# A change to a kernel

A Trainium2 kernel in raw Bass. Each change is traced through the code before it is run; then its result is given, and at the end why.

## The inputs

The reference program's inputs, by name, type and shape:

~~~text
L0_attn_x: float32 [8, 1024, 256]
L0_attn_Mq: float32 [256, 512]
L0_attn_Mk: float32 [256, 512]
L0_attn_Mv: float32 [256, 256]
L0_ffn_w_gate: float32 [704, 256]
L0_ffn_w_up: float32 [704, 256]
L0_ffn_w_down: float32 [256, 704]
L1_attn_w_qkv: float32 [256, 768]
L1_attn_b_qkv: float32 [768]
L1_attn_g_q: float32 [16]
L1_attn_be_q: float32 [16]
L1_attn_g_k: float32 [16]
L1_attn_be_k: float32 [16]
L1_attn_w_proj: float32 [256, 256]
L1_attn_b_proj: float32 [256]
L1_ffn_W: float32 [256, 256]
L1_ffn_b: float32 [256]
L1_ffn_R: float32 [8, 256]
L1_ffn_A: float32 [8, 16, 256]
L1_ffn_B: float32 [8, 256, 16]
~~~

## The kernel

This version passes the check below. Parts that the changes do not touch are left out, as marked.

~~~python
from collections import namedtuple
from contextlib import ExitStack
import numpy as np
import concourse.bass as bass
from concourse import mybir
F32 = mybir.dt.float32
F16 = mybir.dt.float16
I32 = mybir.dt.int32
U32 = mybir.dt.uint32
ALU = mybir.AluOpType
ACT = mybir.ActivationFunctionType
AXX = mybir.AxisListType.X
NB = 8
# ... lines 14 to 28 left out
    at = [[place, k, g] for k, g in enumerate(lanes) for place in [next(g, None)] if place is not None]
# ... lines 30 to 36 left out
def build(nc, a, out):
    with ExitStack() as ctx:
        def sb(name, shape, dt=F32):
            return ctx.enter_context(nc.sbuf_tensor(name, shape, dt))
        def sem(name):
            return ctx.enter_context(nc.semaphore(name))
# ... lines 43 to 47 left out
        wd = sb("wd", [128, 2, 6, 256], F16)
# ... lines 49 to 86 left out
        tqe = [ua((34 + 4 * i) * K, [1024]) for i in range(2)]
        EA3 = sb("EA3", [128, 1024])
        EA = [*(ua((34 + 4 * i) * K, [1024]) for i in range(3)), EA3[:, :]]
        EB = [ub(2 * K * i, [512]) for i in range(8)]
        oTb = ub(16 * K, [1024])
        qop = ub(20 * K, [4, 1024], F16)
        kop = ub(36 * K, [4, 1024], F16)
        xhm, xhh = ub(20 * K, [8, 256]), ub(4 * K, [8, 256])
        tqn = [[ub(at * K + 4 * K * i, [1024]) for i in range(3)] for at in (0, 20)]
        hilo = [ub((12 + 4 * i) * K, [2048], F16).rearrange("p (w l g n) -> p w l g n", w=2, l=2, g=2) for i in range(2)]
        x2_ = [ub(44 * K, [NT, D])] * (NB - 1) + [x[(NB - 1) % 2][:, :, :]]
        xhm_ = [xhm] * NB
        xhm_[NB - 2] = xhm_[NB - 1] = ua(46 * K, [8, 256])
        ght = ub(32 * K, [2, 1024], F16)
        h_, th, hq, hT, hlh = ([[v(at + n * i, [size], dt) for i in range(k)] for v in (ub, ua)] for at, n, k, size, dt in (
            (0, 3072, 2, 768, F32), (6144, 2816, 2, FI, F32), (11776, 2816, 3, FI, F32), (20 * K, 3 * K, 2, 1536, F16),
            (26 * K, 3 * K, 2, 1536, F16)))
        hlh[1] = [ua(42 * K, [1536], F16), EA3[:, 0:768].bitcast(F16)]
        hT = [[v.rearrange("p (n c) -> p n c", c=128) for v in w] for w in hT]
        hlh = [[v.rearrange("p (l n) -> p l n", l=2) for v in w] for w in hlh]
        xhe = x[(NB - 2) % 2][:, :, :]
        qke, sqe = ([ua((8 * i + at) * K, [1024]) for i in range(4)] for at in (0, 4))
        nve, nye, nwe = ([ua(42 * K + 512 * (3 * i + n), [128]) for i in range(2)] for n in range(3))
        tqw = [ub(2816 * i, [FI]) for i in range(8)]
        scw = [[ub(48 * K + 512 * i + 176 * n, [44]) for n in range(2)] for i in range(2)]
        amw = sb("amw", [128, 44])
        raw = {"mq": ub(24 * K, [2, 512]), "mk": ub(28 * K, [2, 512]), "mv": ub(32 * K, [2, 256])}
        xhb = sb("xhb", [128, NT * D])
        xhb_flat = xhb[:, :]
        hlb = xhb_flat.bitcast(F16).rearrange("p (t l n) -> p t l n", t=8, l=2)
        hla = [hlb] * (NB - 1) + [ua(34 * K, [4096], F16).rearrange("p (t l n) -> p t l n", t=8, l=2)]
        tqa = [xhb_flat[:, 1024 * i:1024 * i + 1024] for i in range(2)]
        gates, hid = xhb_flat[:, 0:512], xhb_flat[:, 1024:2048]
        at_ = sb("at_", [128, 2, 256])
        at_flat = at_[:].rearrange("p k n -> p (k n)")
        raw["qkv"] = xhb_flat[:, 0:1536].rearrange("p (k n) -> p k n", k=2)
        raw["proj"] = xhb_flat[:, 1536:2048].rearrange("p (k n) -> p k n", k=2)
        xT0 = sb("xT0", [128, NT, 2, 2, 128], F16)
        xT1 = sb("xT1", [128, NT, 2, 2, 128], F16)
        xT2 = sb("xT2", [128, NT, 2, 2, 128], F16)
        ops_end = [v.rearrange("p (h n) -> p h n", h=4) for v in (
            xhe.rearrange("p t d -> p (t d)").bitcast(F16), xT2[:].rearrange("p t l k c -> p (t l k c)"))]
        hie = [*hilo, *(v.rearrange("p t l k c -> p (t l k c)").rearrange("p (w l g n) -> p w l g n", w=2, l=2, g=2)
                        for v in (xT0[:, 0:4], xT0[:, 4:8]))]
        vaug = sb("vaug", [128, NT, 16, 17])
        oTa = sb("oTa", [128, 256])
        nmaxa = sb("nmaxa", [128, 32])
        nmaxb = sb("nmaxb", [128, 32])
        zz = sb("zz", [128, 8])
        rz = sb("rz", [128, 8])
        LN = "0FHM"
        st, ag, var, rstd = ({s: sb(f"{n}{s}", sh_) for s in "0FHM"} for n, sh_ in (
            ("st", [128, NT, 6]), ("ag", [128, NT, 2]), ("var", [128, NT]), ("rstd", [128, NT])))
        scx, sch = ([sb(f"{n}{i}", [128, 64]) for n in ("am", "sc", "rs")] for i in "xh")
        small = sb("small", [128, 512])
        nm16 = sb("nm16", [32, 2, 128], F16)
        idx = sb("idx", [128, NT, 8], U32)
        pS = ctx.enter_context(nc.psum_tensor("pS", [128, 2048], F32))
        pV = ctx.enter_context(nc.psum_tensor("pV", [128, 512], F32))
        pR = ctx.enter_context(nc.psum_tensor("pR", [128, 1536], F32))
        scr = nc.dram_tensor("scr", [2, 2, 2, 256, 1024], F16, kind="Internal").ap()
        between = nc.dram_tensor("between", [2, 1024, 256], F32, kind="Internal").ap()
        r_full = [sem(f"r_full{k}") for k in range(3)]
        r_mid = [sem(f"r_mid{k}") for k in range(3)]
        r_free = [sem(f"r_free{k}") for k in range(3)]
        s0_in, max0_in, e0_in, rz_in, vs_in, pv0_in = (sem(n) for n in ("s0", "max0", "e0", "rz", "vs", "pv0"))
        o0_in = sem("o0")
        fill0 = [sem(f"fill0_{i}") for i in range(2)]
# ... lines 155 to 161 stand in the diff
        rstd_in = {s: sem(f"rstd{s}") for s in LN}
        xh_in = {s: sem(f"xh{s}") for s in LN}
        hi_in = {s: sem(f"hi{s}") for s in "0HM"}
        hl_in = {s: sem(f"hl{s}") for s in "0FAHM"}
        tr_in = {s: [sem(f"tr{s}{i}") for i in range(2)] for s in "0FAHM"}
        qx_in, qh_in, hz_in, hlh_in = sem("qx"), sem("qh"), sem("hz"), sem("hlh")
        trh_in = [sem(f"trh{i}") for i in range(2)]
        aT_in = sem("aT")
        sq_in, hs_in, hn_in, hi1_in, lo1_in = (sem(n) for n in ("sq", "hs", "hn", "hi1", "lo1"))
        nr_in = [sem(f"nr{i}") for i in range(2)]
        hmd_in, hmp_in = sem("hmd"), sem("hmp")
        spill = [sem(f"spill{i}") for i in range(2)]
        lg_in, gate_in, ex_in, gh_in, xb1_in, xb2_in = (sem(n) for n in ("lg", "gate", "ex", "gh", "xb1", "xb2"))
        x_in = [sem(f"x_in{i}") for i in range(2)]
        stored = [sem(f"stored{i}") for i in range(2)]
        back_in, out_in = sem("back"), sem("out")
        raw0_in, raw1_in, const_in, m_in, w_hi, w_in, ws_in, wq_in, mean_in, fin = (
            sem(n) for n in ("raw0", "raw1", "const", "m_in", "w_hi", "w_in", "ws", "wq", "mean", "fin"))
        wrow = [sem(f"wrow{i}") for i in range(2)]
        gbrow, half_in = sem("gbrow"), sem("half_pow")
        ring = {}
        def bank(u):
            return pR[:, 512 * u.bank:512 * u.bank + 512]
        def r2(w):
            return w.rearrange("(k p) n -> p k n", p=128)
        def rows(v):
            return v.rearrange("(a n) -> a n", a=1).to_broadcast([128, v.shape[0]])
        def tiles_of(v):
            return v.rearrange("(t p) d -> p t d", p=128)
        def parts(v, k, at):
            return v[:, 0, k, at], v[:, 1, k, at]
        def columns_of(xT, k, t):
            return xT[:, t, 0, k, :], xT[:, t, 1, k, :]
        def columns_of_pair(xT, k, tp):
            return xT[:, 2 * tp:2 * tp + 2, 0, k, :], xT[:, 2 * tp:2 * tp + 2, 1, k, :]
        def half_of(v, hf):
            h = v[:, 4 * hf:4 * hf + 4]
            return h.rearrange("p t l n -> p (t l n)") if len(v.shape) == 4 else h.rearrange("p t l k c -> p (t l k) c")
        jobs = []
        for s_, name in enumerate(("L0_ffn_w_gate", "L0_ffn_w_up")):
            for n0 in range(0, FI, 128):
                rn = min(128, FI - n0)
                jobs.append((a[name], n0, rn, 256, s_))
        for n0 in (0, 128):
            jobs.append((a["L0_ffn_w_down"], n0, 128, FI, None))
        def job_to(n, k, w):
            _, n0, rn, _, s_ = jobs[n]
            return wd[0:w, :, k, n0:n0 + 128] if s_ is None else wgu[:, :, k, s_, n0:n0 + rn]
        P_AT = (2.1, 3.5, 6.5, 8.5)
        R_AT = (19.0, 21.6, 25.2, 27.0)
        def project_at(pair, n):
            return 16 * (pair - 1) + (0.0, 0, -1)[pair - 1] + 3.5 * n
        def qkv_at(t):
            return 11 + 9 * (t // 2) + 4 * (t % 2)
        def qkv_end(t):
            return .9 * t - .5
        def sums_end(tp):
            return qkv_end(2 * tp + 1) + 1.5
        def turn_end(tp):
            return 8 + 2 * tp + 2 * (tp // 2)
        def newton(e, done, v, y, w):
            e.tensor_scalar(v, v, 1.0 / 16, EPS, ALU.mult, ALU.add).then_inc(done, 1)
            e.wait_ge(done, 1)
            e.tensor_scalar(y.bitcast(I32), v.bitcast(I32), -0.5, float(0x5F3759DF), ALU.mult, ALU.add).then_inc(done, 1)
            for r in range(3):
                e.wait_ge(done, 2 + 4 * r)
                e.tensor_tensor(w, y, y, ALU.mult).then_inc(done, 1)
                e.wait_ge(done, 3 + 4 * r)
                e.tensor_tensor(w, w, v, ALU.mult).then_inc(done, 1)
                e.wait_ge(done, 4 + 4 * r)
                e.tensor_scalar(w, w, -0.5, 1.5, ALU.mult, ALU.add).then_inc(done, 1)
                e.wait_ge(done, 5 + 4 * r)
                e.tensor_tensor(y, w, y, ALU.mult).then_inc(done, 1)
        def by_norm(e, tp, t):
            v = qke[tp][:, 512 * t:512 * t + 512].rearrange("p (g d) -> p g d", d=16)
            at = 64 * (tp % 2) + 32 * t
            e.wait_ge(nr_in[tp // 2], 14)
            return e.tensor_tensor(v, v, nye[tp // 2][:, at:at + 32].unsqueeze(2).to_broadcast([128, 32, 16]), ALU.mult)
        def sums_at(tp):
            return 17.2 + 9 * tp
        def ffn_at(t):
            return .5 + 6.75 * t
        def ln_at(b, p):
            return 0.71 * p - 7.8 if b == 1 else p
        def v0_at(b, tp):
            return ln_at(b, 34.3 + 2.2 * tp) if b else 57 + tp
        def attn0_at(b, p):
            return -30 + p * 94 / 64 if b == 1 and p < 64 else p
        def fin_at(n):
            return -23.0 + 0.9 * n if n < 20 else 3.3 + .8 * (n - 20)
        def second(b, lane):
            if b == NB - 2:
                return [placed(lambda p: at_step(p, (66.5, 75.5, 79.5, 83.5, 89.5, 96, 103)), lane(b))]
            if b == NB - 1:
                return [placed(lambda p: at_step(p, (-26, -21, -18, -13.5, -11, -7.5, 2)), lane(b, 0)), placed(.5, lane(b, 1))]
            return [lane(b)]
        def at_step(p, to):
            of = (0, 10, 17.7, 19.5, 30, 39, 62)
            n = max(i for i in range(6) if p >= of[i])
            return to[n] + (p - of[n]) * (to[n + 1] - to[n]) / (of[n + 1] - of[n])
        def tiles_in(hf):
            return range(NT) if hf is None else range(4 * hf, 4 * hf + 4)
        def pairs_in(hf):
            return range(4) if hf is None else range(2 * hf, 2 * hf + 2)
        def group_at(b, k):
            return (k // 2, k % 2) if b + 1 < NB else (k % 4, k // 4)
        def group_step(b, hg):
            return 16 * hg if b + 1 < NB else 8 * hg
# ... lines 270 to 276 stand in the diff
            return [xT1[:, 4:8, l, k, :] for l in range(2)]
        def last_rows(tp):
            return [xT1[:, 2 * tp:2 * tp + 2, l, :, :] for l in range(2)]
        def by_tiles(v):
            return v.rearrange("p (t c) -> p t c", t=4)
        def by_pairs(v):
            return v.rearrange("p (t k c) -> p t k c", t=2, k=2)
        def first(b, lane):
            return placed(lambda p: attn0_at(b, p), lane(b))
        def phases(lanes_x, lanes_y):
            weave(*(placed(129.5 * i + at, lane) for i in range(-1, NB + 1) for at, lanes in ((0, lanes_x), (65.5, lanes_y))
                    for lane in lanes(i)))
        def head_at(hg, h):
            return 64 * (h % 2), 2 * (hg % 2) + h // 2
# ... lines 291 to 297 stand in the diff
        def gate_at(b, hf):
            return 26 * b + 18 * (hf or 0)
        block = ctx.enter_context(nc.Block())
        @block.tensor
        def _(e):
            reg = e.alloc_register("flag_pe")
            used, count, mids = 0, [0, 0, 0], [0, 0, 0]
            def take(key, two=True):
                nonlocal used
                k = used % 3
                used += 1
                count[k] += 1
                mids[k] += two
                u = ring[key] = Use(k, count[k], mids[k])
                if u.n > 1:
                    e.wait_ge(r_free[k], u.n - 1)
                return u
            def freed(key):
                u = ring[key]
                e.wait_ge(r_free[u.bank], u.n)
            def by_columns(dst, w, m, start, stop):
                for j in range(0, 128, 32):
                    i = e.matmul(dst[j:j + 32], w[:, j:j + 32], m, start=start, stop=stop)
                return i
            def mm3(dst, w, m, start=True, stop=True):
                by_columns(dst, w[0], m[0], start, False)
                by_columns(dst, w[0], m[1], False, False)
                return by_columns(dst, w[1], m[0], False, stop)
            def transpose(dst, src):
                n = src.shape[0]
                return e.matmul(dst, src, ident[0:n, 0:n], is_transpose=True)
            def project(b, pair, w, jp, place):
                for h in range(2):
                    for k in range(2):
                        yield place
                        if h == k == 0:
                            u = take(("qk0", b, pair, w, jp))
                            e.wait_ge(tr_in["0"][pair // 2], 16 * (b + 1))
                            if b == 1 and pair == 0:
                                e.wait_ge(tr_in["F"][1], 16)
                        i = mm3(bank(u)[:, 256 * h:256 * h + 256],
                                parts((mq, mk)[w], k, slice(128 * (jp + h), 128 * (jp + h) + 128)),
                                columns_of_pair(xT0, k, pair), start=(k == 0), stop=(k == 1))
                i.then_inc(r_full[u.bank], 1)
            def ln0(b):
                if b == 0:
                    yield 20
                    e.wait_ge(const_in, 14)
                    e.wait_ge(m_in, 3)
                for n, (w, jp) in enumerate(((0, 0), (0, 2), (1, 0), (1, 2))):
                    yield from project(b, 0, w, jp, ln_at(b, 43.4 + 4 * n))
            def ln0_values(b):
                for tp in range(4):
                    for t in range(2):
                        for k in range(2):
                            yield v0_at(b, tp)
                            if t == k == 0:
                                u = take(("v0", b, tp), two=False)
                                e.wait_ge(tr_in["0"][tp // 2], 16 * (b + 1))
                            i = mm3(bank(u)[:, 256 * t:256 * t + 256], columns_of(xT0, k, 2 * tp + t),
                                    parts(mv, k, slice(0, 256)), start=(k == 0), stop=(k == 1))
                    i.then_inc(r_full[u.bank], 1)
            def projections(b):
                for pair in range(1, 4):
                    for n, (w, jp) in enumerate(((0, 0), (0, 2), (1, 0), (1, 2))):
                        yield from project(b, pair, w, jp, project_at(pair, n) + .3)
            def attn0(b):
                for n in range(69):
                    yield n
                    if n < 64:
# ... lines 368 to 371 left out
                        if n > 1 or b == 1:
                            e.wait_ge(e0_in, 64 * b + n - 1)
                        elif b > 1:
                            e.wait_ge(e1_in, 256 * (b - 1) - 2 * (1 - n))
                        o = 128 * (g % 4)
                        for w_, qq in ((0, qa), (1, qb)):
                            for jh in range(2):
                                at = 1024 * (n % 2) + 512 * jh
                                i = by_columns(pS[:, at:at + 512], ka[:, c, o:o + 128],
                                               qq[:, 4 * jh:4 * jh + 4, o:o + 128], w_ == 0, w_ == 1)
                        i.then_inc(s0_in, 1)
                    if 3 < n < 68 and n % 8 == 4:
                        yield n + .1
                        values0(b, n - 4)
                    yield n + .8
                    if 2 < n < 67 and n % 8 != 3:
                        values0(b, n - 3)
            def outputs0(b):
                for g in range(8):
                    yield 8 * g + 12.2
                    u = take(("o0T", b, g), two=False)
                    e.wait_ge(o0_in, 8 * b + g + 1)
                    for k in range(2):
                        i = transpose(bank(u)[:, 128 * k:128 * k + 128], oTa[:, 128 * k:128 * k + 128])
                    i.then_inc(r_full[u.bank], 1)
            def values0(b, n):
                g, c = n // 8, n % 8
                if c == 0 and (b or g):
                    if g or b < 2:
                        e.wait_ge(o0_in, 8 * b + g)
                    else:
                        e.wait_ge(o1_in, 8 * (b - 1))
                e.wait_ge(vs_in, 64 * b + n + 1)
                for jg in range(2):
                    for jl in range(4):
                        j = 4 * jg + jl
                        i = e.matmul(pV[32 * jl:32 * jl + 32, 128 * jg:128 * jg + 128], vs[n % 4][:, j, :],
                                     EA[n % 4][:, 128 * j:128 * j + 128], start=(c == 0 and jg == 0), stop=(c == 7),
                                     skip_group_check=True)
                i.then_inc(pv0_in, 1)
            def ffn(b):
                def gate_up(t, hv, s_, place):
                    for k in range(2):
                        yield place
                        if k == 0:
                            u = take(("gu", b, t, hv, s_), two=(s_ == 0))
                            e.wait_ge(tr_in["F"][t // 4], 16 * (b + 1))
                        i = mm3(bank(u)[:, 0:FH], columns_of(xT1, k, t),
                                [wgu[:, l, k, s_, FH * hv:FH * hv + FH] for l in range(2)], start=(k == 0), stop=(k == 1))
                    i.then_inc(r_full[u.bank], 1)
                for t in range(NT + 1):
                    s = ffn_at(t)
                    if t < NT:
                        if b == 0 and t == 0:
                            yield s
                            freed(("w", len(jobs) - 1, 640))
                        for n in range(4):
                            yield from gate_up(t, n // 2, n % 2, s + 1.1 * n + .1)
                    if t:
                        for k in range(6):
                            yield s + 4.5 + 1.1 * (k // 3)
                            if k == 0:
                                u = take(("dn", b, t - 1), two=False)
                                e.wait_ge(trh_in[(t - 1) % 2], 16 * (4 * b + (t - 1) // 2 + 1))
                            i = mm3(bank(u)[:, 0:256], [hT[b > 0][(t - 1) % 2][:, 6 * l + k, :] for l in range(2)],
                                    parts(wd, k, slice(0, 256)), start=(k == 0), stop=(k == 5))
                        i.then_inc(r_full[u.bank], 1)
# ... lines 439 to 444 stand in the diff
                    e.wait_ge(ones_in, 2)
                if k == 0:
                    e.wait_ge(fin, 1)
                    e.reg_load(reg, flag[0:1, 0:1])
                with e.If_cmp(reg, 0, "IS_NE"):
                    if b + 1 == NB and hg < 2:
                        e.wait_ge(keys_late, 96)
                        e.wait_ge(fill1_late[hg], 96)
                    if hg or b + 1 == NB:
                        e.wait_ge(e1_in, 256 * b + 4 * group_step(b, hg))
                    else:
                        e.wait_ge(e0_in, 64 * (b + 2))
                    for n, h in enumerate((0, 2, 1, 3)):
                        row, o = head_at(hg, h)
                        for qc in range(8):
                            if n or qc:
                                e.wait_ge(gmax, 32 * k + 8 * n + qc)
                            for kh in range(2):
                                i = e.matmul(pS[:, 512 * kh:512 * kh + 512], q[row:row + 48, o, 128 * qc:128 * qc + 128],
                                             kk_[row:row + 48, o, 512 * kh:512 * kh + 512])
                            i.then_inc(gsm, 1)
                    e.wait_ge(gmax, 32 * k + 32)
                    transpose(pS[0:32, 0:128], nmaxb[:, :]).then_inc(gT, 1)
                    e.wait_ge(mrow, 64 * (k + 1))
                with e.Else():
                    e.sem_inc(gsm, 32)
                    e.sem_inc(gT, 1)
            def attn1(b):
                for n in range(67):
                    (hg, qh), c = group_at(b, n // 8), n % 8
                    if n < 64:
                        q, kk_ = operands(b, hg)
                        if n == group_step(b, hg):
                            yield n - .1
                            general(b, hg)
                        yield n
                        if b + 1 == NB and n == 4:
                            e.wait_ge(keys_late, 96)
                        if b + 1 == NB and n in (32, 40):
                            e.wait_ge(fill1_late[hg], 96)
                        for hl in range(4):
                            if n or b + 1 == NB:
                                e.wait_ge(e1_in, 256 * b + 4 * (n - 1) + hl + 1)
                            else:
                                e.wait_ge(e0_in, 64 * (b + 2) - (hl < 2))
                            row, o = head_at(hg, hl)
                            e.matmul(pS[:, 512 * hl:512 * hl + 512], kk_[row:row + 50, o, 128 * c:128 * c + 128],
                                     q[row:row + 50, o, 512 * qh:512 * qh + 512]).then_inc(s1_in, 1)
                    yield n + .6
                    if 0 < n < 65:
                        values1(b, n - 1)
            def outputs_end():
                for k in range(2):
                    yield (56.3, 66.9)[k]
                    u = take(("aT", k))
                    o = ring["oT", NB - 1, 5 + 2 * k]
                    e.wait_ge(r_free[o.bank], o.n)
                    for t in range(4):
                        i = transpose(bank(u)[:, 128 * t:128 * t + 128], at_flat[:, 128 * t:128 * t + 128])
                    i.then_inc(r_full[u.bank], 1)
            def outputs1(b):
                for k in range(8):
                    yield 8 * k + 10.2
                    u = take(("oT", b, k), two=False)
                    e.wait_ge(o1_in, 8 * b + k + 1)
                    for t in range(4):
                        i = transpose(bank(u)[:, 128 * t:128 * t + 128], oTb[:, 512 * (k % 2) + 128 * t:512 * (k % 2) + 128 * t + 128])
                    i.then_inc(r_full[u.bank], 1)
            def values1(b, n):
# ... lines 514 to 520 left out
                elif c == 0:
# ... lines 522 to 630 left out
            def prep_bias():
# ... lines 632 to 634 left out
                for k in range(2):
                    i = e.matmul(bank(u)[:, 0:256], bval[:, k:k + 1].to_broadcast([128, 128]), raw["proj"][:, k, :],
# ... lines 637 to 673 left out
        def _(e):
# ... lines 675 to 686 left out
            def ln0(b):
                if b == 0:
# ... lines 689 to 700 left out
                    for c, name in enumerate(("g_q", "be_q", "g_k", "be_k")):
                        e.dma_start(gb[:, c:c + 1], a["L1_attn_" + name].rearrange("(a n) -> a n", a=1).to_broadcast([8, 16])).then_inc(raw1_in, 16)
# ... lines 703 to 893 left out
        def _(e):
# ... lines 895 to 920 left out
            def quant(done, n0, src, dst, n, tmp, scales, scale=1.0, free=(), shared=False):
# ... lines 922 to 925 left out
                wide = lambda v: v[:, 0:nb].unsqueeze(2).to_broadcast([128, nb, 16])
# ... lines 927 to 1118 left out
            def outputs1(b):
                for n in range(8, 67):
                    if n > 8 and (n - 3) % 8 == 7:
# ... lines 1122 to 1129 left out
                        elif k > 1:
# ... lines 1131 to 1135 left out
                        e.tensor_tensor(to,
                                        ar[:, :, :, 0:16], rc.unsqueeze(3).to_broadcast([128, 4, 4, 16]), ALU.mult).then_inc(r_free[u.bank], 1)
# ... lines 1138 to 1155 left out
            def moe_x3(b, hf=None):
                for tp in pairs_in(hf):
# ... lines 1158 to 1161 left out
                    elif tp == 0:
# ... lines 1163 to 1174 left out
            def moe_gate(b, half_=None):
# ... lines 1176 to 1197 left out
                e.tensor_tensor(ex, lg, l8[:, :, 0:1].to_broadcast([128, m, 8]), ALU.subtract).then_inc(gate_in, 1)
# ... lines 1199 to 1209 left out
                it = iota[:, :].unsqueeze(1).to_broadcast([128, m, 8])
                e.wait_ge(gate_in, done)
                e.tensor_tensor(w2, it, ids[:, :, 0:1].to_broadcast([128, m, 8]), ALU.is_equal).then_inc(gate_in, 1)
                e.tensor_tensor(gt, it, ids[:, :, 1:2].to_broadcast([128, m, 8]), ALU.is_equal).then_inc(gate_in, 1)
# ... lines 1214 to 1224 left out
                e.tensor_tensor(gt, gt, r8.unsqueeze(2).to_broadcast([128, m, 8]), ALU.mult).then_inc(gate_in, 1)
# ... lines 1226 to 1232 left out
                e.tensor_tensor(hg_, hg_, g_.unsqueeze(2).to_broadcast([128, 8 * m, 16]), ALU.mult).then_inc(gh_in, 1)
# ... lines 1234 to 1336 left out
            def prep_heads():
# ... lines 1338 to 1347 left out
                e.tensor_tensor(wv, wv, mean[:, 0:64].rearrange("p (k g) -> p k g", k=2).unsqueeze(3).to_broadcast([128, 2, 32, 16]),
                                ALU.add).then_inc(mean_in, 1)
                e.tensor_tensor(bv, bv, mean[:, 64:96].unsqueeze(2).to_broadcast([128, 32, 16]), ALU.add).then_inc(mean_in, 1)
# ... lines 1351 to 1413 left out
        def _(e):
# ... lines 1415 to 1423 left out
            e.memset(wd[:, :, 5, :], 0.0).then_inc(const_in, 1)
            def spread(s, b, at):
# ... lines 1426 to 1429 left out
                e.tensor_tensor(rstd[s][:, :], var[s][:, :], half[:, 0:1].to_broadcast([128, NT]), ALU.pow).then_inc(rstd_in[s], 1)
            def attn0(b):
                for m in range(64):
# ... lines 1433 to 1440 left out
                    e.tensor_tensor(vs[m % 4], vv[:, :, 32 * c:32 * c + 32], rz[:, c:c + 1].unsqueeze(2).to_broadcast([128, 8, 32]), ALU.mult).then_inc(vs_in, 1)
# ... lines 1442 to 1450 left out
            def ffn_in(b):
                for hf in range(2):
# ... lines 1453 to 1457 left out
                    e.tensor_tensor(rstd["F"][:, at], var["F"][:, at], half[:, 0:1].to_broadcast([128, 4]), ALU.pow).then_inc(rstd_in["F"], 1)
# ... lines 1459 to 1523 left out
            def heads_norm(b):
                for tp in range(4):
# ... lines 1526 to 1544 left out
                    for t in range(2):
                        yield sums_at(tp) + 3.9 + .6 * t
                        qg = qk[:, 512 * t:512 * t + 512].rearrange("p (g d) -> p g d", d=16)
                        e.tensor_tensor(qg, qg, y[:, 32 * t:32 * t + 32].unsqueeze(2).to_broadcast([128, 32, 16]), ALU.mult).then_inc(hn_in, 1)
# ... lines 1549 to 1569 left out
            def moe_rstd(b, hf=None):
# ... lines 1571 to 1578 left out
                e.tensor_tensor(rstd["M"][:, at], var["M"][:, at], half[:, 0:1].to_broadcast([128, 4]), ALU.pow).then_inc(rstd_in["M"], 1)
# ... lines 1580 to 1586 left out
            def prep_weights():
                for n, (_, _, rn, cols, _) in enumerate(jobs):
# ... lines 1589 to 1591 left out
                    sw, rw = (v[0:rn, 0:m].unsqueeze(2).to_broadcast([rn, m, 16]) for v in scw[n % 2])
# ... lines 1593 to 1623 left out
        def _(e):
# ... lines 1625 to 1631 left out
            def fill(b, pair, w):
# ... lines 1633 to 1637 left out
                for par in range(2):
                    for dst, r0, l in rows_of:
                        e.dma_start(dst[r0:r0 + 64, par::2, o:o + 256], sh[64 * par:64 * par + 64, w, l, :, :]).then_inc(fill0[pair % 2], 16)
# ... lines 1641 to 1671 left out
                    u = ring["proj", b, tiles_in(half_)[-1]]
                    e.wait_ge(r_full[u.bank], u.n)
                    e.wait_ge(hl_in["M"], 4 * b + 2 * hf + 2)
                    halves("M", b, hf, xT1, hlb if b + 1 < NB else hla[b])
            def heads_H(b):
                for hf in range(2):
                    yield 9.1 + 4 * hf if b + 1 < NB else -3 + .6 * hf
                    if b:
                        u = ring["v", b - 1, 7]
                        e.wait_ge(r_full[u.bank], u.n)
                    e.wait_ge(hl_in["H"], 4 * b + 2 * hf + 2)
                    halves("H", b, hf, xT2, hlb if b + 1 < NB else hla[b])
            def ln0(b):
                for hf in range(2):
                    yield ln_at(b, 31.4 + 2.2 * hf)
                    if b:
                        u = ring["qk0", b - 1, 3, 1, 2]
                        e.wait_ge(r_full[u.bank], u.n)
                    e.wait_ge(hl_in["0"], 2 * b + hf + 1)
                    halves("0", b, hf, xT0, hl0)
                yield ln_at(b, 59.5)
                if b == 1:
                    e.wait_ge(s0_in, 64)
                elif b:
                    u = ring["dn", b - 1, 7]
                    e.wait_ge(r_full[u.bank], u.n)
                for w in range(2):
                    fill(b, 0, w)
            def projections(b):
                for pair in range(1, 4):
                    for w in range(2):
                        yield project_at(pair, 2 * w + 1) + 1.6
                        if w == 0 and pair > 1:
                            e.wait_ge(s0_in, 64 * b + 16 * (pair - 1))
                        fill(b, pair, w)
            def moe_in(b):
                if b + 1 == NB:
                    return
                yield 20.1
                if b:
                    e.wait_ge(out_in, 16 * b)
                e.wait_ge(stored[b % 2], 16 * (b // 2 + 1))
                e.dma_start(x2_[b], tiles_of(between[b % 2])).then_inc(back_in, 16)
            def moe_out(b, hf=None):
                ts = tiles_in(hf)
                yield 61 if hf is None else 40.5 + 2.9 * ts[-1]
                for t in ts[-3:]:
                    u = ring["base", b, t]
                    e.wait_ge(r_free[u.bank], u.n)
                at = slice(ts[0], ts[-1] + 1)
                e.dma_start(tiles_of(out[b])[:, at, :], x2_[b][:, at, :]).then_inc(out_in, 16)
            def heads_store(b):
                if b + 1 == NB:
                    return
                yield 21.6
                e.wait_ge(xb1_in, 8 * b + 8)
                if b > 1:
                    e.wait_ge(back_in, 16 * (b - 1))
                e.dma_start(tiles_of(between[b % 2]), x[b % 2][:, :, :]).then_inc(stored[b % 2], 16)
                if b + 2 < NB:
                    yield 25
                    e.wait_ge(stored[b % 2], 16 * (b // 2 + 1))
                    load_x(b + 2)
            def put(b, tp, hl):
                e.dma_start(scr[b % 2, :, :, :, 256 * tp:256 * tp + 256].rearrange("w l (g p) n -> p (w l g) n", p=128),
                            hl.rearrange("p w l g n -> p (w l g) n")).then_inc(spill[tp % 2], 16)
            def heads_end():
# ... lines 1739 to 1746 stand in the diff
                        e.wait_ge(lo1_in, 8 * b + 2 * tp + 2)
                        put(b, tp, hie[tp])
                    yield turn_end(2 * hf + 1) + .4
                    for i in range(2):
                        e.wait_ge(spill[i], 32 * b + 16 * (hf + 1))
                    cols = slice(512 * hf, 512 * hf + 512)
                    for par in range(2):
                        for s_ in range(3):
                            at = 64 * par + 16 * s_
                            e.dma_start(kop[at:at + 16, :, cols], scr[b % 2, 1, s_ % 2, 0:128, cols].rearrange(
                                "(h p d) n -> p d h n", p=2, d=16)[par]).then_inc((keys_in, keys_late)[hf], 16)
                    if hf == 0:
                        half_queries(b, 0, 0)
                half_queries(b, 1, 0)
                for hg in range(2):
                    half_queries(b, hg, 1)
            def half_queries(b, hg, hf):
                o, cols = 2 * (hg % 2), slice(512 * hf, 512 * hf + 512)
                for par in range(2):
                    for s_ in range(3):
                        at = 64 * par + 16 * s_
                        e.dma_start(qop[at:at + 16, o:o + 2, cols],
                                    scr[b % 2, 0, s_ // 2, 64 * hg:64 * hg + 64, cols].rearrange(
                                        "(h p d) n -> p d h n", p=2, d=16)[par]).then_inc((fill1, fill1_late)[hf][hg], 16)
            def heads(b):
                if b:
                    yield 20
                    e.wait_ge(s1_in, 256 * b)
                for tp in range(4):
                    yield sums_at(tp) + 8
                    hl = hilo[tp % 2]
                    if b == 0 and tp == 0:
                        e.wait_ge(ones_in, 2)
                    e.wait_ge(lo1_in, 8 * b + 2 * tp + 2)
                    put(b, tp, hl)
                    yield sums_at(tp) + 9.6
                    e.wait_ge(spill[tp % 2], 32 * b + 16 * (tp // 2 + 1))
                    for par in range(2):
                        for s_ in range(3):
                            at = 64 * par + 16 * s_
                            e.dma_start(kop[at:at + 16, :, 256 * tp:256 * tp + 256],
                                        scr[b % 2, 1, s_ % 2, 0:128, 256 * tp:256 * tp + 256].rearrange(
                                            "(h p d) n -> p d h n", p=2, d=16)[par]).then_inc(keys_in, 16)
# ... lines 1790 to 1808 stand in the diff
                        at = 64 * par + 16 * s_
                        for w_, dst, l in ((0, q, s_ // 2), (1, kk_, s_ % 2)):
                            if w_ == 0 or hg > 1:
                                e.dma_start(dst[at:at + 16, o:o + 2, :],
                                            scr[b % 2, w_, l, 64 * hg:64 * hg + 64, :].rearrange(
                                                "(h p d) n -> p d h n", p=2, d=16)[par]).then_inc(group_in(b, hg)[0], 16)
            def general(b, hg):
                k, o = 4 * b + hg, 2 * (hg % 2)
                if k == 0:
                    e.wait_ge(fin, 1)
                    e.reg_load(reg, flag[0:1, 0:1])
                with e.If_cmp(reg, 0, "IS_NE"):
                    e.wait_ge(glo, k + 1)
                    for par in range(2):
                        for c in range(2):
                            at = 64 * par + 48 + c
                            e.dma_start(operands(b, hg)[0][at:at + 1, o:o + 2, :].rearrange("a h (c n) -> a (h c) n", n=128),
                                        nm16[16 * par:16 * par + 16, c, :]).then_inc(mrow, 16)
                with e.Else():
                    e.sem_inc(mrow, 64)
            def attn1(b):
                for hg in range(4):
                    yield group_step(b, hg) - .1
                    general(b, hg)
                    if hg == 0 and b + 1 == NB:
# ... lines 1834 to 1845 stand in the diff
                        queries(b, hg + 1)
            def prep():
                for n, (src, n0, rn, cols, _) in enumerate(jobs):
                    yield 4 * n - 4
                    if n > 1:
                        e.wait_ge(wq_in, 5 * (n - 1))
                    e.dma_start(tqw[4 * (n % 2)][0:rn, 0:cols], src[n0:n0 + rn, :]).then_inc(wrow[n % 2], 16)
                yield 57
                for n in range(2):
                    e.wait_ge(wq_in, 65 + 5 * n)
                    e.dma_start(tqw[4 * n][:, 0:256], a["L1_ffn_W"][128 * n:128 * n + 128, :]).then_inc(wrow[n], 16)
                yield 62
                u = ring["W", 0, 1]
                e.wait_ge(r_full[u.bank], u.n)
                for o in range(2):
                    for n in range(8):
                        e.dma_start(tqw[0][:, 256 * o + 16 * n:256 * o + 16 * n + 16], a["L1_ffn_B"][n, o * 128:(o + 1) * 128, :]).then_inc(wrow[0], 16)
                yield 63.6
                u = ring["A", 1]
                e.wait_ge(r_full[u.bank], u.n)
                for c, name in enumerate(("g_q", "be_q", "g_k", "be_k")):
                    e.dma_start(small[0:1, 16 * c:16 * c + 16], a["L1_attn_" + name].rearrange("(a n) -> a n", a=1)).then_inc(gbrow, 16)
            def lanes_x(i):
                return [*([placed(1.4, attn1(i - 1)), moe_in(i - 1), moe_A(i - 1)] if within(i - 1) else []), *([ffn_in(i), ffn(i)] if within(i) else []), *([ln0(i + 1)] if within(i + 1) else [])]
            def lanes_y(i):
                return [*([first(i + 1, projections)] if within(i + 1) else []), *([placed(-6, prep())] if i < 0 else []),
                        *([v for lane in (moe_M, moe_out) for v in second(i - 1, lane)] if within(i - 1) else []),
                        *([heads_H(i), heads_store(i), heads(i) if i + 1 < NB else heads_end()] if within(i) else [])]
            phases(lanes_x, lanes_y)
            e.wait_ge(out_in, 16 * (NB + 1))
            for i in range(2):
                e.wait_ge(stored[i], 16 * (NB // 2 - i))
                e.wait_ge(spill[i], 32 * NB)
_INS = ['L0_attn_x', 'L0_attn_Mq', 'L0_attn_Mk', 'L0_attn_Mv', 'L0_ffn_w_gate', 'L0_ffn_w_up', 'L0_ffn_w_down',
        'L1_attn_w_qkv', 'L1_attn_b_qkv', 'L1_attn_g_q', 'L1_attn_be_q', 'L1_attn_g_k', 'L1_attn_be_k',
        'L1_attn_w_proj', 'L1_attn_b_proj', 'L1_ffn_W', 'L1_ffn_b', 'L1_ffn_R', 'L1_ffn_A', 'L1_ffn_B']
def kernel(**inputs):
    import numpy as _np
    import concourse.bacc as _bacc
    from concourse import mybir as _mybir
    from concourse.bass_utils import run_bass_kernel_spmd as _run
    nc = _bacc.Bacc("TRN2", target_bir_lowering=False, num_devices=1, dynamic_dma_scratch_size=1024)
    arrays, args = {}, {}
    for name in _INS:
        v = _np.ascontiguousarray(inputs[name])
        arrays[f"in_{name}"] = v
        args[name] = nc.dram_tensor(f"in_{name}", v.shape, _mybir.dt.from_np(v.dtype), kind="ExternalInput").ap()
    out = nc.dram_tensor("out_0", (8, 1024, 256), _mybir.dt.float32, kind="ExternalOutput").ap()
    build(nc, args, out)
    r = _run(nc, [arrays], core_ids=[0])
    return r.results[0]["out_0"]
~~~

## The check

Each version is built for the chip and then run in the instruction-level simulator with its race detector on. The run must end, and the outputs must be finite and agree with the reference within bounds. A version can fail by a data race, a semaphore race, a deadlock, NaN or inf, wrong values, a read of memory that it has not written, or a refusal by the build. The simulator fills memory that was never written with NaN and refuses most reads of bytes that still belong to an earlier tile.

## Change 1, to the kernel above

~~~diff
--- before.py
+++ after.py
@@ -155,7 +155,7 @@
         s1_in, e1_in, pv1_in, o1_in, rc_in = (sem(n) for n in ("s1", "e1", "pv1", "o1", "rc"))
         fill1 = [sem(f"fill1_{i}") for i in range(2)]
         fill1_end, fill1_late = ([sem(f"fill1_{n}{i}") for i in range(2)] for n in ("end", "late"))
-        keys_late = sem("keys_late")
+        keys_late, zeros_in, zeros_end = sem("keys_late"), sem("zeros"), sem("zeros_end")
         keys_in, ones_in = sem("keys"), sem("ones")
         gsm, gmax, gT, ghi, glo, mrow = (sem(n) for n in ("gsm", "gmax", "gT", "ghi", "glo", "mrow"))
         stat_in = {s: sem(f"stat{s}") for s in LN}
@@ -270,7 +270,7 @@
         def operands(b, hg):
             return (qop, kop) if b + 1 < NB or hg < 2 else ops_end
         def group_in(b, hg):
-            return (fill1[hg % 2], fill1_at(b, hg)) if b + 1 < NB or hg < 2 else (fill1_end[hg % 2], 16 * 18)
+            return (fill1[hg % 2], fill1_at(b, hg)) if b + 1 < NB or hg < 2 else (fill1_end[hg % 2], 16 * 14)
         def at_end(b, hf):
             return b + 1 == NB and hf == 1
         def last_blocks(k):
@@ -291,7 +291,7 @@
         def within(b):
             return 0 <= b < NB
         def fill1_at(b, hg):
-            return 16 * (22 * b + 10 + 12 * (hg // 2))
+            return 16 * (18 * b + 6 + 12 * (hg // 2))
         def norm(tp, n):
             at = 256 * (tp % 2) + 64 * (n + 1)
             return small[:, at:at + 64]
@@ -439,6 +439,10 @@
             def general(b, hg):
                 k = 4 * b + hg
                 e.wait_ge(*group_in(b, hg))
+                if hg == 0:
+                    e.wait_ge(zeros_in, 32 * (b + 1))
+                elif hg == 2 and b + 1 == NB:
+                    e.wait_ge(zeros_end, 32)
                 q, kk_ = operands(b, hg)
                 if hg == 0:
                     e.wait_ge(keys_in, 384 * b + (384 if b + 1 < NB else 96))
@@ -1739,8 +1743,7 @@
                 b = NB - 1
                 yield 2
                 e.wait_ge(s1_in, 256 * b)
-                for hg in range(2):
-                    no_maxima(b, hg)
+                no_maxima(b, 0)
                 for hf in range(2):
                     for tp in (2 * hf, 2 * hf + 1):
                         yield turn_end(tp) + .3
@@ -1790,19 +1793,15 @@
                 yield 56.5
                 if b == 0:
                     e.wait_ge(const_in, 14)
+                no_maxima(b, 0)
                 for hg in range(2):
                     queries(b, hg)
             def no_maxima(b, hg):
+                for at in (48, 112):
+                    e.dma_start(operands(b, hg)[0][at:at + 2, :, :].rearrange("a h (c n) -> a (h c) n", n=256),
+                                wd[64:66, 0, 5, :].unsqueeze(1).to_broadcast([2, 16, 256])).then_inc(zeros_end if hg else zeros_in, 16)
+            def queries(b, hg):
                 o = 2 * (hg % 2)
-                for par in range(2):
-                    for c in range(2):
-                        at = 64 * par + 48 + c
-                        e.dma_start(operands(b, hg)[0][at:at + 1, o:o + 2, :].rearrange("a h (c n) -> a (h c) n", n=128),
-                                    wd[64:80, 0, 5, 0:128]).then_inc(group_in(b, hg)[0], 16)
-            def queries(b, hg, zero=True):
-                o = 2 * (hg % 2)
-                if hg < 2 and zero:
-                    no_maxima(b, hg)
                 q, kk_ = operands(b, hg)
                 for par in range(2):
                     for s_ in range(3):
@@ -1834,12 +1833,12 @@
                         yield .2
                         u = ring["v", b, 7]
                         e.wait_ge(r_full[u.bank], u.n)
+                        no_maxima(b, 2)
                         for n in (2, 3):
-                            no_maxima(b, n)
                             for at in (48, 112):
                                 e.dma_start(ops_end[1][at:at + 2, 2 * n - 4:2 * n - 2, :],
                                             kop[at:at + 2, 2 * n - 4:2 * n - 2, :]).then_inc(fill1_end[n % 2], 16)
-                            queries(b, n, False)
+                            queries(b, n)
                     if hg in (1, 2) and b + 1 < NB:
                         yield 16 * hg + .5
                         e.wait_ge(s1_in, 256 * b + 64 * hg)
~~~

### Trace

1. The hunks in order.
- Semaphores: `zeros_in` and `zeros_end` are added beside `keys_late`.
- `group_in`: the end-block constant goes from `16 * 18` to `16 * 14` on `fill1_end`.
- `fill1_at`: `16 * (22 * b + 10 + ...)` becomes `16 * (18 * b + 6 + ...)` on `fill1`.
- PE `general`: it gains a wait on `zeros_in` at hg 0, and on `zeros_end` at hg 2 of the last block.
- `heads_end`: two `no_maxima` calls become one.
- `heads`: `no_maxima(b, 0)` is called before the queries. `no_maxima` is rewritten as two DMAs over rows 48:50 and 112:114 of all four head slots, from `wd[64:66, 0, 5, :]`. `queries` loses its `zero` argument.
- `attn1` on the DMA queue: one `no_maxima(b, 2)` replaces those for 2 and 3.

2. `fill1` counts. For hg 0 and 1, `queries` runs par 0..1 and s_ 0..2, and only w_ = 0 passes `if w_ == 0 or hg > 1`, giving 6 DMAs. For hg 2 and 3 both w_ pass, giving 12. Each `fill1[i]` gets 18 DMAs per block.
- b = 0: hg 0 waits 16*6 = 96, and hg 2 waits 16*18 = 288.
- b = 3: hg 1 waits 16*60 = 960. The earlier total is 54 DMAs plus 6, so it matches.
- b = 7: hg 0 waits 16*132 = 2112. Seven blocks give 126, and `half_queries(b, hg, 0)` adds 2*3 = 6, so 132 matches. The late halves go to `fill1_late` and do not count.
- The old constants were the same plus four zero DMAs (22 and 10), so they agree with the passing code.

3. `fill1_end` counts. For n = 2 and 3, two row copies of ones from `kop` plus 12 query DMAs make 14, or 224. The wait `16 * 14` is the full total, so no partial completion can satisfy it.

4. `zeros_in` counts. `no_maxima(b, 0)` issues two DMAs of 16 each, so 32 per block: b = 0 gives 32, b = 3 gives 128, and b = 7 (from `heads_end`) gives 256. PE waits `32 * (b + 1)`, the same values. `no_maxima(b, 2)` is called once, `zeros_end if hg` takes the other semaphore, and 32 equals the wait. Each is a full count of everything issued so far, as the Trainium skill's DMA page requires (an intermediate value does not say which bytes landed).

5. Could block b+1's zero DMAs help meet block b's wait? Block b+1 first passes `e.wait_ge(s1_in, 256 * b)` with its own b, in `heads` or `heads_end`, on the same issuing engine. `s1_in` reaches that only after all 256 score matmuls of the previous block, which PE issues after that block's `general(b, 0)`. The increments are therefore ordered after the earlier wait. For `fill1`, `queries(b, 2)` follows `s1_in` at 256b + 64, again past PE's hg 0 wait.

6. Does anything read the rows without having waited? PE reads `row:row + 50`, which includes rows 48, 49, 112 and 113. For b < 7, `group_at` gives hg = k // 2, so hg 0 comes first. For b = 7, hg = k % 4 and `group_step` is 8 * hg, so `general` runs at n = 0, 8, 16 and 24. Hg 0 leads hg 1 and hg 2 leads hg 3 on one in-order engine. The new waits stand before `If_cmp`, so both branches take them. Hg 1 and hg 3 are covered by program order.

7. In blocks 0 to 6, hg 2 and 3 reuse `qop` with o = 0 and 2. `queries` writes rows 64*par + 16*s_ up to 47 within each half, never 48 or 49. The zeros stay, and when the flag is set `nm16` overwrites them for each group, as before.

8. Do the zero writes collide with the `nm16` writes? The `general` DMA waits `glo >= k + 1`, which depends on PE's maxima work for that group. That follows PE's wait on `zeros_in` or `zeros_end`. The zeros now reach slots 2:4 through a semaphore seen at hg 0, even earlier than hg 1's `nm16`. The previous block's `nm16` completes before PE's `mrow` wait, hence before `s1_in` reaches 256b. The lines that raise `glo` are left out but are not changed.

9. Has the written region grown at a moment when other tenants hold it? Old `no_maxima(b, 0)` wrote slots 0:2 and `no_maxima(b, 1)` wrote 2:4, with only query DMAs and no wait between them. The new call writes the same rows 48:50 and 112:114 across 0:4 at the same yield, 56.5. In `heads_end` both were issued together, directly after the `s1_in` wait.
For `ops_end[0]`, the writes to 2:4 move ahead of `queries(b, 2)`, but both orders come after `r_full` of `ring["v", b, 7]` with no wait in between. No new overlap appears.

10. Shapes. `operands(b, 0)[0][at:at + 2, :, :]` is [2, 4, 1024]. With n = 256, c = 4, so `(h c)` is 16 and the shape is [2, 16, 256]. Steps h = 1024 and c = 256 merge, since 4*256 = 1024. The source `wd[64:66, 0, 5, :]` is [2, 256], and `unsqueeze(1).to_broadcast([2, 16, 256])` gives the same shape. `ops_end[0]` comes from x with NT*D = 2048 fp32 per partition, or 4096 F16, which is 4 by 1024 as well.
Partitions come from dim 0 on both sides, and both types are F16, so no cast arises. The Trainium skill's DMA rules allow a source to repeat, while each destination element must be named once. The destination names each element once.

11. Are all 256 source columns zero and written? `e.memset(wd[:, :, 5, :], 0.0)` clears every partition and column. `job_to` writes `wd[0:w, ..., k, ...]`. FI is 704, since `tqw` steps 2816 bytes per fp32 row of FI, so chunk 5 has 64 rows and w = 64 there. Rows 64 and 65 remain zero. The old source used columns 0:128 only, while columns 128:256 come from the same memset. `const_in` is waited for at 14 in block 0 before the first call, and later calls are behind that wait on the same issuing engine.

12. Call sites. Printed calls are `queries(b, hg)`, `queries(b, n)` and `queries(b, hg + 1)`, all with two arguments. In the b = 7 path, `ops_end[1]` ones copies still count on `fill1_end`. The DMAs go out from an HWDGE engine with two-row outer dimensions, so fewer engines share the data, but each still brings its semaphore by 16. Descriptor counts are tens, far from 65,535. Two more semaphores stay under the 256 on the core, of which some are reserved, by the printed lists.

13. Could a cycle arise? PE at `general(b, 0)` waits for zero DMAs issued before the query DMAs it already waits for on `fill1`. In the last block, `no_maxima(b, 2)` precedes the copies and queries that `fill1_end` already demands. Neither new wait asks for anything issued later than an existing one.

14. Weighing. Every count matches its total, every reader is behind a full-count wait, and the written bytes are unchanged. The riskiest new access is PE's hg 1 read of slots 2:4 in rows 48:50, whose zeros are no longer counted on `fill1[1]`. It is closed by `e.wait_ge(zeros_in, 32 * (b + 1))` at hg 0 on the same in-order engine. The remaining doubt lies in omitted lines that might wait on `fill1` by number. The forecast is that the version passes.

Verdict before the run: it passes the check (chance of passing: 94 in 100).

### Result

The version passed the check.

## Why change 1 passed

A near version failed with a semaphore race:

~~~text
SemaphoreRace: SP (I-79773) increments semaphore 130:zeros from 256 to 272 and is not ordered after PE (I-51803)'s wait for it >= 256, which can be met by SP (I-79709) (incremented it to 240), SP (I-79710) (incremented it to 256) and also by SP (I-79710) (incremented it to 256) and this update: on hardware the wait may pass after either.
~~~

From that version to this one:

~~~diff
--- before.py
+++ after.py
@@ -156,5 +156,5 @@
         fill1 = [sem(f"fill1_{i}") for i in range(2)]
         fill1_end, fill1_late = ([sem(f"fill1_{n}{i}") for i in range(2)] for n in ("end", "late"))
-        keys_late, zeros_in = sem("keys_late"), sem("zeros")
+        keys_late, zeros_in, zeros_end = sem("keys_late"), sem("zeros"), sem("zeros_end")
         keys_in, ones_in = sem("keys"), sem("ones")
         gsm, gmax, gT, ghi, glo, mrow = (sem(n) for n in ("gsm", "gmax", "gT", "ghi", "glo", "mrow"))
@@ -440,6 +440,8 @@
                 k = 4 * b + hg
                 e.wait_ge(*group_in(b, hg))
-                if hg == 0 or b + 1 == NB and hg == 2:
-                    e.wait_ge(zeros_in, 32 * (b + 1 + hg // 2))
+                if hg == 0:
+                    e.wait_ge(zeros_in, 32 * (b + 1))
+                elif hg == 2 and b + 1 == NB:
+                    e.wait_ge(zeros_end, 32)
                 q, kk_ = operands(b, hg)
                 if hg == 0:
@@ -1798,5 +1800,5 @@
                 for at in (48, 112):
                     e.dma_start(operands(b, hg)[0][at:at + 2, :, :].rearrange("a h (c n) -> a (h c) n", n=256),
-                                wd[64:66, 0, 5, :].unsqueeze(1).to_broadcast([2, 16, 256])).then_inc(zeros_in, 16)
+                                wd[64:66, 0, 5, :].unsqueeze(1).to_broadcast([2, 16, 256])).then_inc(zeros_end if hg else zeros_in, 16)
             def queries(b, hg):
                 o = 2 * (hg % 2)
~~~

The change leaves `zeros_in` with one producer per block. `no_maxima(b, 0)` issues two DMAs of 16, so PE's `e.wait_ge(zeros_in, 32 * (b + 1))` is met only by the full sum: 32 at b = 0 and 256 at b = 7. The next block's zeros come after SP's `e.wait_ge(s1_in, 256 * b)`, which needs PE matmuls that follow the earlier wait.

The easiest place to break it is the last block, where `no_maxima(b, 2)` issues a second pair. The wait directly before it is on `r_full` of `ring["v", b, 7]`, and the message shows that this does not order it after PE's wait for 256.

The near version put that pair on `zeros_in` as well. Its message says that SP's update from 256 to 272 is not ordered after PE's wait for >= 256, which can be met by the updates to 240 and 256 and also by the update to 256 together with this one. On hardware a later DMA's completions could then fill the count for an unlanded earlier one.

Here `.then_inc(zeros_end if hg else zeros_in, 16)` moves the pair to its own semaphore, waited for at 32. The deciding rule is the message's; the Trainium skill's DMA page agrees: two DMAs in flight must not share a semaphore that is waited for at a partial sum.

The trace in hindsight. The forecast was right. Step 4 decided it: 32 per block, 256 at b = 7, and the hg 2 pair on "the other semaphore" with 32 as its full total. Step 5 ordered the next block's increments behind `s1_in`. The counts recompute: 18 `fill1` DMAs per block, 132 at b = 7, and 14 on `fill1_end`.

The gap is that no step asked whether the last block's second pair could run ahead of PE's wait for 256, so the reason for `zeros_end` went unstated, and step 14 named a different risk. Step 11's w = 64 rested on a caller left out, and step 8's `glo` order on left-out lines. The pass settles step 14's doubt about an unseen numbered wait on `fill1`, for the simulator only.

To carry over. When several DMAs' increments are merged onto one semaphore, check for every wait that each later increment is ordered after that wait or after the increments that it counts; a second batch in the same block that the wait does not count needs such an order or its own semaphore.
